# Gated attention and a ternary-weight gated feed-forward, in eight tiles

A Trainium2 kernel in raw Bass, and a series of changes to it. Each change is traced through the code, then its result is given.

The kernel runs one unrolled step loop on each engine, with the eight tiles 16 steps apart, and the tables `SUMS_AT`, `NORM_AT`, `FF_AT` and the late forms of the last two say at which step each stage of a tile is due. The tensor engine computes scores, transposes and feed-forward matmuls; the scalar engine exponentiates, casts and copies out of PSUM; the vector engine takes maxima, normalizes and multiplies; and Pool does attention sums and scaling for the early tiles. Three PSUM banks `sr` are handed out in the order of `RING`, and `ring_free` makes an entry wait for the consumer of the entry three places before it. Single buffers such as `xt` and `ht`, and two-deep ones such as `num`, `xn` and `z`, are passed on by counting semaphores, each wait naming the count that a tile should have produced. From `LATE_NORM` and `LATE` on, some Pool and scalar stages of a tile move to the vector engine.

## The inputs

The reference program's inputs, by name, type and shape:

~~~text
x: float32 [16, 64, 256]
ctx_2048: float32 [16, 64, 256]
g_xattn: float32 [1]
g_ffn: float32 [1]
L0_xattn_gamma: float32 []
L0_ffn_w_gate: float32 [1024, 256]
L0_ffn_w_up: float32 [1024, 256]
L0_ffn_w_down: float32 [256, 1024]
L0_ffn_ln_weight: float32 [1024]
~~~

## The kernel

This version passes the check below. Parts that the changes do not touch are left out, as marked.

~~~python
import concourse.bass as bass
from concourse import mybir
from contextlib import ExitStack
F32 = mybir.dt.float32
BF16 = mybir.dt.bfloat16
ALU = mybir.AluOpType
ACT = mybir.ActivationFunctionType
AX = mybir.AxisListType
P = 128
UNITS, ROWS, COLS = 16, 64, 256
TILES, DH = 8, 8
INNER = 1024
KC, IC = COLS // P, INNER // P
PER = UNITS
TOTAL = TILES * PER
SPAN = UNITS * COLS
HALF = SPAN // 2
LN_EPS, CLIP_EPS, RMS_EPS = 1e-5, 1e-5, 1e-6
QMAX = 127.0
ROUND = 1.5 * 2.0 ** 23
TWO_ONES = 1.0 + 0x3F80 / 2.0 ** 23
KROWS = 9 * DH
PAIRS = TILES // 2 - 1
DMA = 16
STACKS = 3
VBUFS = 3
LAG = 18
PR_BUFS = 3
LATE, LATE_NORM = 4, 5
EDGES = [0, 4] + list(range(8, TOTAL - 7, 8)) + [TOTAL - 4, TOTAL]
GROUPS = list(zip(EDGES[:-1], EDGES[1:]))
GROUP_OF = [next(h for h, (lo, hi) in enumerate(GROUPS) if lo <= n < hi) for n in range(TOTAL)]
ENDS = {hi: h for h, (lo, hi) in enumerate(GROUPS)}
SUMS_AT = {"copy0": 30, "copy1": 38, "sums": 39, "tokens": 42, "invert": 44, "inv_out": 45, "inv_in": 48, "attention": 51}
NORM_AT = {"mean": 54, "var": 55, "norm": 56, "max_x": 58, "scale_x": 59, "int_x": 61, "turn_x": 63, "copy_x": 64}
FF_AT = {"gu0": 66, "tanh0": 68, "z0": 70, "gu1": 74, "tanh1": 76, "z1": 78, "square": 81, "weigh": 79, "max_y": 83,
         "scale_y": 84, "int_y": 88, "turn_h": 93, "copy_h": 94, "down": 101, "result": 103}
LATE_NORM_AT = {"mean": 54, "norm": 56, "int_x": 58, "turn_x": 60, "copy_x": 61}
LATE_FF_AT = {"gu0": 66, "gu1": 67, "tanh0": 68, "z0": 70, "tanh1": 70, "sq0": 71, "z1": 72, "sq1": 73, "rms": 75,
              "scale_y": 78, "int_y": 80, "turn_h": 86, "copy_h": 87, "down": 89, "result": 91}
STEPS = PER * TILES + 90
def due(item, n):
    for t in range(TILES):
        for table in (SUMS_AT, LATE_NORM_AT if t >= LATE_NORM else NORM_AT, LATE_FF_AT if t >= LATE else FF_AT):
            if item in table and n == PER * t + table[item]:
                return t
    return None
def place(n):
    t, k = divmod(n, PER)
    return t, k // 8, (k // 4) % 2, k % 4
def unit_of(n):
    t, r, a, g = place(n)
    return 8 * r + 2 * g + a
def ring_order():
    order = []
    for n in range(STEPS):
        if n - 1 in ENDS:
            order.append(("turn", ENDS[n - 1]))
        if 0 <= n - LAG < TOTAL:
            order.append(("score", n - LAG))
        for item in ("down", "turn_x", "turn_h"):
            t = due(item, n)
            if t is not None:
                order += [("low", t), ("high", t)] if item == "turn_h" and t >= LATE else [(item, t)]
    return order
RING = ring_order()
SLOT = {who: i for i, who in enumerate(RING)}
def high_half(ap):
    return ap.bitcast(BF16).rearrange("p (n two) -> p n two", two=2)[:, :, 1]
def build(nc, xh_d, kh_d, vt_d, gx_d, gf_d, gamma_d, wg_d, wu_d, wd_d, lnw_d, scr_q, scr_k, scr_o, scr_i, out_d):
    ctx = ExitStack()
    with ctx:
        def sb(name, shape, dt):
            return ctx.enter_context(nc.sbuf_tensor(name, shape, dt))
        def ps(name, shape, dt):
            return ctx.enter_context(nc.psum_tensor(name, shape, dt))
        def sem(name):
            return ctx.enter_context(nc.semaphore(name))
        xh = sb("xh", [P, TILES, COLS], F32)
        kh = sb("kh", [P, TILES, COLS], F32)
        qf = sb("qf", [P, TILES, COLS], F32)
        rq = sb("rq", [P, 2, COLS], F32)
        rk = sb("rk", [P, 2, COLS], F32)
        qp = sb("qp", [P, TILES, 3, COLS], BF16)
        kp = sb("kp", [P, TILES, 3, COLS], BF16)
        qs = sb("qs", [P, STACKS, SPAN], BF16)
# ... lines 87 to 165 left out
        inv_out = [sem(f"inv_out{n}") for n in range(2)]; inv_in = [sem(f"inv_in{n}") for n in range(2)]
        att_done = sem("att_done"); finished = sem("finished")
        tanhed = sem("tanhed"); gated = sem("gated")
        w_abs = sem("w_abs"); w_summed = sem("w_summed"); w_stat = sem("w_stat")
# ... lines 170 to 183 left out
        def bank(kind, at):
            return sr[SLOT[kind, at] % 3]
        def halves_of(kind, at):
            return bank(kind, at)[:, :].bitcast(BF16).rearrange("p (c n) -> p c n", n=P)
        def shifts_in(h):
            return DMA * sum(1 if hi - lo == 8 else 2 for lo, hi in GROUPS[h % 2:h + 1:2])
        def group_rows(h):
            lo, hi = GROUPS[h]
            return 2 * (hi - lo)
        @block.sync
        def _(sp):
            out_v = out_d.rearrange("(u j d) n -> j d u n", u=UNITS, j=TILES)
            def load_xk(lo, hi, at):
                cols = slice(lo * COLS, hi * COLS)
                sp.dma_start(xh[:, lo:hi, :].rearrange("p t n -> p (t n)"), xh_d[:, cols]).then_inc(x_in[at], DMA)
                sp.dma_start(kh[:, lo:hi, :].rearrange("p t n -> p (t n)"), kh_d[:, cols]).then_inc(k_in[at], DMA)
            def q_to_dram(t):
                sp.dma_start(scr_q[t].rearrange("a d u c -> (d u) a c"), qp[:, t, :, :]).then_inc(q_out[t], DMA)
            def k_to_dram(t):
                scr = scr_k[t].rearrange("a d u c -> (d u) a c")
                sp.dma_start(scr[:, 0:3, :], kp[:, t, :, :]).then_inc(k_out[t], DMA)
                sp.dma_start(scr[:, 3:5, :], kp[:, t, 0:2, :]).then_inc(k_out[t], DMA)
            def load_keys(t, lo, hi, arrived):
                for r in range(3):
                    src = scr_k[t, r:r + 3].rearrange("a d u c -> (a d) (u c)")[:, lo:hi]
                    sp.dma_start(ks[r:KROWS:3, t % STACKS, lo:hi], src).then_inc(arrived, DMA)
            def load_queries(t):
                src = scr_q[t].rearrange("a d u c -> (a d) (u c)")
                sp.dma_start(qs[0:KROWS, t % STACKS, :], bass.AP(src.tensor, src.offset, [
                    [SPAN, 3 * DH], [0, 3], [1, SPAN]])).then_inc(stack_in[t % STACKS], DMA)
            def wait_parts(t):
                sp.wait_ge(q_out[t], DMA)
                sp.wait_ge(k_out[t], 2 * DMA)
            def next_stack(t):
                buf = t % STACKS
                wait_parts(t)
                if t >= STACKS:
                    sp.wait_ge(scored, PER * (t - STACKS + 1))
                    sp.dma_start(qs[KROWS:KROWS + 2, buf, :], qs[KROWS + 2:KROWS + 4, buf, :]).then_inc(stack_in[buf], DMA)
                else:
                    sp.wait_ge(k_ones, t + 1)
                    sp.wait_ge(q_zero, t + 1)
# ... lines 226 to 236 left out
            def shift_rows(h):
# ... lines 238 to 242 left out
                if hi - lo == 8:
                    sp.dma_start(row.rearrange("o (h q) -> o h q", q=P), mp[0:rows, h % 2, :]).then_inc(shift_in[h % 2], DMA)
                else:
                    row = row.rearrange("o (g k q) -> o g k q", g=4, q=P)
                    for c in range(KC):
                        sp.dma_start(row[:, :, 2 * a + c, :], mp[c:rows:2, h % 2, :]).then_inc(shift_in[h % 2], DMA)
            def sums_to_dram(t):
                sp.wait_ge(o_copied, 2 * t + 2)
                sp.dma_start(scr_o[t].rearrange("r p n -> p r n"), osb[:, t % 2, :, :]).then_inc(sums_out[t % 2], DMA)
            def sums_by_token(t):
                sp.wait_ge(sums_out[t % 2], DMA * (t // 2 + 1))
                if t >= 2:
                    sp.wait_ge(inverted, t - 1)
                    sp.wait_ge(finished, t - 1)
                src = scr_o[t]
                sp.dma_start(den[:, t % 2, :], bass.AP(src.tensor, src.offset + DH * COLS, [
# ... lines 259 to 261 left out
            def inv_to_dram(t):
                sp.wait_ge(inverted, t + 1)
                sp.dma_start(scr_i[t].rearrange("u d n -> d u n"), inv[:, t % 2, :]).then_inc(inv_out[t % 2], DMA)
            def inv_by_token(t):
                sp.wait_ge(inv_out[t % 2], DMA * (t // 2 + 1))
                if t >= 2:
                    sp.wait_ge(finished, t - 1)
                src = scr_i[t]
                sp.dma_start(invt[:, t % 2, :], bass.AP(src.tensor, src.offset, [
                    [0, DH], [COLS, UNITS], [1, COLS]])).then_inc(inv_in[t % 2], DMA)
            def store(t):
                sp.wait_ge(o_ready, t + 1)
                sp.dma_start(out_v[t], ot[:, t % 2, :]).then_inc(o_out[t % 2], DMA)
            def load_pair(pair):
                load_xk(2 + 2 * pair, 4 + 2 * pair, 2 + pair)
            def load_values(at, lo, hi):
                each = UNITS * DH
                sp.dma_start(vt[:, :, lo:hi, :, :].rearrange("p c j u d -> p c (j u d)"),
                             vt_d.rearrange("(c p) n -> p c n", p=P)[:, :, lo * each:hi * each]).then_inc(vt_in[at], DMA)
# ... lines 281 to 333 left out
        def _(pool):
            steps = [0]
            def step(ins):
                steps[0] += 1
                ins.then_inc(pool_step, 1)
                pool.wait_ge(pool_step, steps[0])
            def ones_rows(buf):
                nc.gpsimd.memset(ks[64:128, buf, :].bitcast(F32), TWO_ONES).then_inc(k_ones, 1)
                pool.wait_ge(k_ones, buf + 1)
            def rstd_q(lo, hi):
                pool.wait_ge(q_mean, hi)
                step(nc.gpsimd.tensor_scalar(ve[:, lo:hi], mv[:, lo:hi, 1], LN_EPS, None, ALU.add))
                nc.gpsimd.tensor_tensor(rs[:, lo:hi], ve[:, lo:hi], mhalf[:, 0:hi - lo], ALU.pow).then_inc(q_rstd, hi - lo)
# ... lines 347 to 367 left out
            def clear_values(buf):
                step(nc.gpsimd.memset(vw[:, buf, :, :, :, :], 0.0))
                for a in range(2):
                    step(nc.gpsimd.memset(vw[:, buf, a, :, :, 16 * a + 8:16 * a + 16], 1.0))
# ... lines 372 to 387 left out
            def fill_values(t):
                for a in range(2):
                    src = vt[:, :, t, :, :].rearrange("p c (g two) d -> p c g two d", two=2)[:, :, :, a, :]
                    nc.gpsimd.tensor_scalar(vw[:, t % VBUFS, a, :, :, 16 * a:16 * a + 8], src, cx[:, :], None,
                                            ALU.mult).then_inc(v_filled, 1)
# ... lines 393 to 405 left out
            def add_attention(t):
                pool.wait_ge(inv_in[t % 2], DMA * (t // 2 + 1))
                pool.wait_ge(num_in[t % 2], DMA * (t // 2 + 1))
                nc.gpsimd.tensor_tensor(num[:, t % 2, :], num[:, t % 2, :], invt[:, t % 2, :], ALU.mult).then_inc(att_done, 1)
                pool.wait_ge(att_done, t + 1)
                nc.gpsimd.tensor_tensor(xh[:, t, :], xh[:, t, :], num[:, t % 2, :], ALU.add).then_inc(finished, 1)
            def col(v, t):
                return v[:, t:t + 1]
            def norm_x(t):
                pool.wait_ge(a_mean, t + 1)
                step(nc.gpsimd.tensor_scalar(col(ve2, t), mv2[:, t, 1:2], LN_EPS, None, ALU.add))
                step(nc.gpsimd.tensor_tensor(col(rs2, t), col(ve2, t), mhalf[:, 0:1], ALU.pow))
                step(nc.gpsimd.tensor_scalar(col(nm2, t), mv2[:, t, 0:1], -1.0, None, ALU.mult))
                nc.gpsimd.tensor_scalar(xn[:, t % 2, :], xh[:, t, :], col(nm2, t), col(rs2, t),
                                        ALU.add, ALU.mult).then_inc(a_normed, 1)
            def rstd_x(t):
                pool.wait_ge(a_var, t - LATE_NORM + 1)
                nc.gpsimd.tensor_tensor(col(rs2, t), col(ve2, t), mhalf[:, 0:1], ALU.pow).then_inc(a_rstd, 1)
            def scales_x(t):
                nc.gpsimd.tensor_scalar(col(ghs, t), col(ams, t), wgh[:, 0:1], None, ALU.mult).then_inc(a_scaled, 1)
                step(nc.gpsimd.tensor_scalar(col(hsc, t), col(ams, t), col(ams, t), wgu[:, 0:1], ALU.mult, ALU.mult))
                nc.gpsimd.tensor_scalar(col(us2, t), col(hsc, t), col(hsc, t), 1.0 / INNER, ALU.mult, ALU.mult).then_inc(a_scaled, 1)
            def scale_x(t):
                pool.wait_ge(a_max, t + 1)
                step(nc.gpsimd.tensor_scalar(col(ams, t), col(am, t), CLIP_EPS, 1.0 / QMAX, ALU.max, ALU.mult))
                step(nc.gpsimd.tensor_tensor(col(asc, t), col(ams, t), mone[:, 0:1], ALU.pow))
                pool.wait_ge(a_normed, t + 1)
                nc.gpsimd.tensor_scalar(xn[:, t % 2, :], xn[:, t % 2, :], col(asc, t), ROUND, ALU.mult, ALU.add).then_inc(a_round, 1)
                scales_x(t)
            def late_scales_x(t):
                pool.wait_ge(a_clip, t - LATE_NORM + 1)
                scales_x(t)
            def weigh(t):
                pool.wait_ge(z_done, 2 * t + 2)
                if t >= 2:
                    pool.wait_ge(y_int, t - 1)
                nc.gpsimd.tensor_tensor(y[:, t % 2, :], z[:, t % 2, :], lnw[:, :], ALU.mult).then_inc(y_done, 1)
            def scale_y(t):
                pool.wait_ge(squared, t + 1)
                pool.wait_ge(a_scaled, 2 * t + 2)
# ... lines 446 to 454 left out
            def rstd_y(t):
                pool.wait_ge(y_var, t - LATE + 1)
                nc.gpsimd.tensor_tensor(col(rh, t), col(vh, t), mhalf[:, 0:1], ALU.pow).then_inc(y_rstd, 1)
            def cut_weight(n):
                pool.wait_ge(w_rounded, n + 1)
                nc.gpsimd.tensor_scalar(wf[:, n, :], wf[:, n, :], ROUND + 1.0, ROUND - 1.0, ALU.min, ALU.max).then_inc(w_cut, 1)
                pool.wait_ge(w_cut, n + 1)
                nc.gpsimd.tensor_scalar(wt[:, n, :], wf[:, n, :], -ROUND, 1.0, ALU.add, ALU.mult).then_inc(w_ready, 1)
            for n in range(3 * PER, STEPS):
                T, p = divmod(n, PER)
                if p == 0 and T < TILES:
                    pool.wait_ge(pv_done, 8 * (T - VBUFS + 1))
# ... lines 467 to 470 left out
                t = due("attention", n)
                if t is not None and t < LATE_NORM:
                    add_attention(t)
                t = due("norm", n)
                if t is not None:
                    if t < LATE_NORM:
                        norm_x(t)
                    else:
                        rstd_x(t)
                        late_scales_x(t)
                t = due("scale_x", n)
                if t is not None:
                    scale_x(t)
                t = due("weigh", n)
                if t is not None:
                    if t == 0:
                        pool.wait_ge(lnw_in, DMA)
                    weigh(t)
                t = due("scale_y", n)
                if t is not None:
                    if t < LATE:
                        scale_y(t)
                    else:
                        rstd_y(t)
        @block.scalar
        def _(act):
            def cast(dst, src, done):
                nc.scalar.activation(dst, src, ACT.Copy).then_inc(done, 1)
# ... lines 499 to 513 left out
            def key_pair(pair, part, done):
                two = slice(2 + 2 * pair, 4 + 2 * pair)
                k = kh[:, two, :].rearrange("p t n -> p (t n)")
                cast(kp[:, two, part, :], high_half(k).rearrange("p (t n) -> p t n", n=COLS), done)
            def query_pair(pair, part, done):
                two = slice(2 + 2 * pair, 4 + 2 * pair)
                q = qf[:, two, :].rearrange("p t n -> p (t n)")
                cast(qp[:, two, part, :], high_half(q).rearrange("p (t n) -> p t n", n=COLS), done)
# ... lines 522 to 525 left out
            def load_weight(n):
                chunks = (KC, KC, IC)[n]
                act.dma_start(wf[:, n, :].rearrange("p (c n) -> p c n", c=chunks), w_v[n]).then_inc(w_in[n], DMA)
            def first_parts(pair):
                act.wait_ge(k_in[2 + pair], DMA)
                key_pair(pair, 0, k1_cast)
                act.wait_ge(q_normed, 4 + 2 * pair)
                query_pair(pair, 0, q1_cast)
            def second_parts(pair):
                act.wait_ge(k1_left, 3 + pair)
                key_pair(pair, 1, k2_cast)
                act.wait_ge(q1_left, 3 + pair)
                query_pair(pair, 1, q2_cast)
# ... lines 539 to 545 left out
            def cast_maxima(h):
                rows = 2 * group_rows(h)
                act.wait_ge(max_turned, h + 1)
                if h >= 2:
                    act.wait_ge(shift_in[h % 2], shifts_in(h - 2))
                nc.scalar.activation(mp[0:rows, h % 2, :], halves_of("turn", h)[0:rows, 0, :], ACT.Copy).then_inc(max_cast, 1)
            def copy_sums(t, r):
                act.wait_ge(pv_done, 8 * t + 4 * r + 4)
                if t >= 2:
                    act.wait_ge(sums_out[t % 2], DMA * (t // 2))
                nc.scalar.activation(osb[:, t % 2, r, :], ob[:, r, :], ACT.Copy).then_inc(o_copied, 1)
            def sum_weight(n):
                act.wait_ge(w_in[n], DMA)
                nc.scalar.activation(wt[:, n, :], wf[:, n, :], ACT.Abs, accum_out=wsum[:, n:n + 1]).then_inc(w_abs, 1)
            def round_weight(n):
                act.wait_ge(w_stat, 2)
                nc.scalar.activation(wf[:, n, :], wf[:, n, :], ACT.Copy, scale=winv[:, n:n + 1], bias=ROUND).then_inc(w_rounded, 1)
            def int_x(t):
                act.wait_ge(a_round, t + 1)
                if t >= 1:
                    act.wait_ge(x_turned, t)
                nc.scalar.activation(xi[:, :], xn[:, t % 2, :], ACT.Copy, bias=-ROUND).then_inc(x_int, 1)
            def copy_xt(t):
                act.wait_ge(x_turned, t + 1)
                if t >= 1:
                    act.wait_ge(gu_done, 2 * t)
                nc.scalar.activation(xt[:, :, :], halves_of("turn_x", t)[:, 0:KC, :], ACT.Copy).then_inc(x_copied, 1)
            def tanh_gate(t, h):
                act.wait_ge(gu_done, 2 * t + h + 1)
                act.wait_ge(a_scaled, 2 * t + 1)
                if t >= 1:
                    act.wait_ge(z_done, 2 * (t - 1) + h + 1)
                gate = mb[0] if t >= LATE and h else gb
                if t == 0 and h == 0:
                    act.wait_ge(k3_done, 3)
                nc.scalar.activation(th[:, h, :], gate[:, :], ACT.Tanh, scale=ghs[:, t:t + 1]).then_inc(tanh_done, 1)
            def square_half(t, h):
                half = slice(h * 512, (h + 1) * 512)
                i = 2 * (t - LATE) + h
                act.wait_ge(z_done, 2 * t + h + 1)
                if i >= 1:
                    act.wait_ge(sq_half, i)
                else:
                    act.wait_ge(squared, LATE)
                nc.scalar.activation(sq[:, half], z[:, t % 2, half], ACT.Square, accum_out=ss2[:, t, h:h + 1]).then_inc(sq_half, 1)
            def square(t):
                act.wait_ge(z_done, 2 * t + 2)
                if t >= 1:
                    act.wait_ge(squared, t)
                nc.scalar.activation(sq[:, :], z[:, t % 2, :], ACT.Square, accum_out=ss[:, t:t + 1]).then_inc(squared, 1)
            def int_y(t):
                act.wait_ge(y_scaled, t + 1)
                if t >= 1:
                    act.wait_ge(h_turned, t)
                nc.scalar.activation(yi[:, :], y[:, t % 2, :], ACT.Copy, bias=-ROUND).then_inc(y_int, 1)
            def copy_ht(t):
                act.wait_ge(h_turned, t + 1)
                if t >= 1:
                    act.wait_ge(down_done, t)
                nc.scalar.activation(ht[:, :, :], halves_of("turn_h", t), ACT.Copy).then_inc(h_copied, 1)
            def int_low(t):
                i = t - LATE
                act.wait_ge(yr_half, 2 * i + 1)
                if i >= 1:
                    act.wait_ge(low_turned, i)
                else:
                    act.wait_ge(h_turned, LATE)
                nc.scalar.activation(yi[:, 0:512], y[:, t % 2, 0:512], ACT.Copy, bias=-ROUND).then_inc(yi_low, 1)
            def copy_low(t):
                act.wait_ge(low_turned, t - LATE + 1)
                act.wait_ge(down_done, t)
                nc.scalar.activation(ht[:, 0:IC // 2, :], halves_of("low", t)[:, 0:IC // 2, :], ACT.Copy).then_inc(low_copied, 1)
            for n in range(STEPS):
                if n - 2 in ENDS:
                    cast_maxima(ENDS[n - 2])
                t = due("copy_x", n)
                if t is not None:
                    copy_xt(t)
                t = due("copy_h", n)
                if t is not None:
                    if t < LATE:
                        copy_ht(t)
                    else:
                        copy_low(t)
                if 0 <= n - LAG < TOTAL:
                    exp(n - LAG)
                if n in (4, 11, 19):
                    first_parts((4, 11, 19).index(n))
                if n in (8, 16, 24):
                    second_parts(n // 8 - 1)
                if n in (20, 26, 32):
                    load_weight((n - 20) // 6)
                if n == 38:
                    act.dma_start(lnw[:, :], lnw_d.rearrange("(a n) -> a n", a=1).to_broadcast((P, INNER))).then_inc(lnw_in, DMA)
                if n in (40, 45, 50):
                    sum_weight((n - 40) // 5)
                if n in (53, 55, 57):
                    round_weight((n - 53) // 2)
                for r in range(2):
                    t = due(f"copy{r}", n)
                    if t is not None:
                        copy_sums(t, r)
                t = due("int_x", n)
                if t is not None:
                    int_x(t)
                for h in range(2):
                    t = due(f"tanh{h}", n)
                    if t is not None:
                        tanh_gate(t, h)
                    t = due(f"sq{h}", n)
                    if t is not None:
                        square_half(t, h)
                t = due("square", n)
                if t is not None:
                    square(t)
                t = due("int_y", n)
                if t is not None:
                    if t < LATE:
                        int_y(t)
                    else:
                        int_low(t)
        @block.vector
        def _(dve):
            def mean_q(t):
                nc.vector.bn_stats(stats[:, t, :], xh[:, t, :]).then_inc(q_stat, 1)
                dve.wait_ge(q_stat, t + 1)
                nc.vector.bn_aggr(mv[:, t, :], stats[:, t, :]).then_inc(q_mean, 1)
            def zero_rows(buf):
                nc.vector.memset(qs[64:128, buf, :].bitcast(F32), 0.0).then_inc(q_zero, 1)
            def split_q(t):
                dve.wait_ge(q_rstd, t + 1)
                nc.vector.tensor_scalar(qf[:, t, :], xh[:, t, :], mv[:, t, 0:1], rs[:, t:t + 1],
                                        ALU.subtract, ALU.mult).then_inc(q_normed, 1)
                dve.wait_ge(q_normed, t + 1)
                nc.vector.tensor_tensor(rq[:, t, :], qf[:, t, :], high_half(qf[:, t, :]), ALU.subtract).then_inc(q1_left, 1)
                dve.wait_ge(q1_left, t + 1)
                nc.vector.tensor_tensor(qp[:, t, 2, :], rq[:, t, :], high_half(rq[:, t, :]), ALU.subtract).then_inc(q3_done, 1)
            def split_k(t):
                nc.vector.tensor_tensor(rk[:, t, :], kh[:, t, :], high_half(kh[:, t, :]), ALU.subtract).then_inc(k1_left, 1)
                dve.wait_ge(k1_left, t + 1)
                nc.vector.tensor_tensor(kp[:, t, 2, :], rk[:, t, :], high_half(rk[:, t, :]), ALU.subtract).then_inc(k3_done, 1)
            zero_rows(0)
            dve.wait_ge(x_in[0], DMA)
            mean_q(0)
            dve.wait_ge(k_in[0], DMA)
            split_k(0)
            dve.wait_ge(x_in[1], DMA)
            mean_q(1)
            split_q(0)
            dve.wait_ge(k_in[1], DMA)
            split_k(1)
            split_q(1)
            zero_rows(1)
            def mean_pair(pair):
                dve.wait_ge(x_in[2 + pair], DMA)
                for t in (2 + 2 * pair, 3 + 2 * pair):
                    mean_q(t)
            mean_pair(0)
            zero_rows(2)
            def gate_values():
                dve.wait_ge(tanhed, 1)
                nc.vector.tensor_scalar(cx[:, :], tg[:, 0:1], gates[:, 2:3], None, ALU.mult).then_inc(gated, 1)
            def reduce(n):
                h = GROUP_OF[n]
                lo, hi = GROUPS[h]
                t, r, a, g = place(n)
                at = 2 * g + a if hi - lo == 8 else g
                if n == lo and h >= 2:
                    dve.wait_ge(max_split, h - 1)
# ... lines 715 to 721 left out
                    dve.wait_ge(max_turned, h - 1)
                parts = mxp[:, h % 2, :, :].rearrange("p n r -> p (n r)")
                nc.vector.tensor_copy(parts[:, 0:rows], mx[:, h % 2, 0:rows]).then_inc(max_high, 1)
                dve.wait_ge(max_high, h + 1)
                nc.vector.tensor_tensor(parts[:, rows:2 * rows], mx[:, h % 2, 0:rows], parts[:, 0:rows], ALU.subtract).then_inc(max_split, 1)
            def invert(t):
                dve.wait_ge(den_in[t % 2], DMA * (t // 2 + 1))
                if t >= 2:
                    dve.wait_ge(inv_out[t % 2], DMA * (t // 2))
                nc.vector.reciprocal(inv[:, t % 2, :], den[:, t % 2, :]).then_inc(inverted, 1)
            def weigh_means():
                dve.wait_ge(w_summed, 1)
                nc.vector.tensor_scalar(wmean[:, :], ub[:, 0:3], 1.0 / (COLS * INNER), CLIP_EPS, ALU.mult, ALU.max).then_inc(w_stat, 1)
                dve.wait_ge(w_stat, 1)
                nc.vector.reciprocal(winv[:, :], wmean[:, :]).then_inc(w_stat, 1)
                nc.vector.tensor_scalar(cd[:, :], wmean[:, 2:3], tg[:, 1:2], 1.0 / QMAX, ALU.mult, ALU.mult).then_inc(w_stat, 1)
                nc.vector.tensor_scalar(wgh[:, :], wmean[:, 0:1], 0.5, None, ALU.mult).then_inc(w_stat, 1)
                nc.vector.tensor_scalar(wgu[:, :], wmean[:, 0:1], wmean[:, 1:2], 0.5, ALU.mult, ALU.mult).then_inc(w_stat, 1)
            def mean_x(t):
                dve.wait_ge(finished, t + 1)
                nc.vector.bn_stats(st2[:, t, :], xh[:, t, :]).then_inc(a_stat, 1)
            def var_x(t):
                dve.wait_ge(a_stat, t + 1)
                nc.vector.bn_aggr(mv2[:, t, :], st2[:, t, :]).then_inc(a_mean, 1)
            def max_x(t):
                dve.wait_ge(a_normed, t + 1)
                nc.vector.tensor_reduce(am[:, t:t + 1], xn[:, t % 2, :], axis=AX.X, op=ALU.max,
                                        apply_absolute_value=True).then_inc(a_max, 1)
            def late_norm(t):
                i = t - LATE_NORM
                dve.wait_ge(a_mean, t + 1)
                nc.vector.tensor_scalar(ve2[:, t:t + 1], mv2[:, t, 1:2], LN_EPS, None, ALU.add).then_inc(a_var, 1)
            def late_scale_x(t):
                i = t - LATE_NORM
                dve.wait_ge(a_rstd, i + 1)
                nc.vector.tensor_scalar(xn[:, t % 2, :], xh[:, t, :], mv2[:, t, 0:1], rs2[:, t:t + 1],
                                        ALU.subtract, ALU.mult).then_inc(a_normed, 1)
                max_x(t)
                dve.wait_ge(a_max, t + 1)
                nc.vector.tensor_scalar(ams[:, t:t + 1], am[:, t:t + 1], CLIP_EPS, 1.0 / QMAX, ALU.max, ALU.mult).then_inc(a_clip, 1)
                dve.wait_ge(a_clip, i + 1)
                nc.vector.reciprocal(asc[:, t:t + 1], ams[:, t:t + 1]).then_inc(a_scale, 1)
                dve.wait_ge(a_scale, i + 1)
                nc.vector.tensor_scalar(xn[:, t % 2, :], xn[:, t % 2, :], asc[:, t:t + 1], ROUND, ALU.mult, ALU.add).then_inc(a_round, 1)
            def late_attention(t):
                dve.wait_ge(inv_in[t % 2], DMA * (t // 2 + 1))
                dve.wait_ge(num_in[t % 2], DMA * (t // 2 + 1))
                nc.vector.tensor_tensor(num[:, t % 2, :], num[:, t % 2, :], invt[:, t % 2, :], ALU.mult).then_inc(att_done, 1)
                dve.wait_ge(att_done, t + 1)
                nc.vector.tensor_tensor(xh[:, t, :], xh[:, t, :], num[:, t % 2, :], ALU.add).then_inc(finished, 1)
            def gate_up(t, h):
                gate, up = mb if t >= LATE and h else (gb, ub)
                half = slice(h * 512, (h + 1) * 512)
                dve.wait_ge(tanh_done, 2 * t + h + 1)
                nc.vector.scalar_tensor_tensor(out=th[:, h, :], in0=th[:, h, :], scalar=1.0, in1=gate[:, :],
                                               op0=ALU.add, op1=ALU.mult).then_inc(z_half, 1)
                dve.wait_ge(z_half, 2 * t + h + 1)
                if t >= 2 and h == 0:
                    if t - 2 < LATE:
                        dve.wait_ge(squared, t - 1)
                        dve.wait_ge(y_done, t - 1)
                    else:
                        dve.wait_ge(sq_half, 2 * (t - 1 - LATE))
                        dve.wait_ge(y_half, 2 * (t - 1 - LATE))
                nc.vector.tensor_tensor(z[:, t % 2, half], up[:, :], th[:, h, :], ALU.mult).then_inc(z_done, 1)
            def late_weigh(t, h):
                half = slice(h * 512, (h + 1) * 512)
                i = 2 * (t - LATE) + h
                if i == 0:
                    dve.wait_ge(lnw_in, DMA)
                if h == 0:
                    if t - 2 < LATE:
                        dve.wait_ge(y_int, t - 1)
                    else:
                        dve.wait_ge(yi_low, t - 1 - LATE)
                        dve.wait_ge(yi_high, t - 1 - LATE)
                dve.wait_ge(z_done, 2 * t + h + 1)
                nc.vector.tensor_tensor(y[:, t % 2, half], z[:, t % 2, half], lnw[:, half], ALU.mult).then_inc(y_half, 1)
                dve.wait_ge(y_half, i + 1)
                nc.vector.tensor_reduce(ym2[:, t, h:h + 1], y[:, t % 2, half], axis=AX.X, op=ALU.max,
                                        apply_absolute_value=True).then_inc(ym_half, 1)
            steps = [LATE]
            def step(ins):
                steps[0] += 1
                ins.then_inc(y_step, 1)
                dve.wait_ge(y_step, steps[0])
            def late_rms(t):
                def col(v):
                    return v[:, t:t + 1]
                dve.wait_ge(sq_half, 2 * (t - LATE) + 2)
                dve.wait_ge(a_scaled, 2 * t + 2)
# ... lines 813 to 816 left out
            def late_scale_y(t):
                def col(v):
                    return v[:, t:t + 1]
# ... lines 820 to 830 left out
                if i >= 1:
                    dve.wait_ge(high_turned, i)
                else:
                    dve.wait_ge(h_turned, LATE)
                nc.vector.tensor_scalar(yi[:, 512:INNER], y[:, t % 2, 512:INNER], -ROUND, None, ALU.add).then_inc(yi_high, 1)
            def copy_high(t):
                dve.wait_ge(high_turned, t - LATE + 1)
                dve.wait_ge(down_done, t)
                nc.vector.tensor_copy(ht[:, IC // 2:IC, :], halves_of("high", t)[:, 0:IC // 2, :]).then_inc(high_copied, 1)
            def max_y(t):
                dve.wait_ge(y_done, t + 1)
                nc.vector.tensor_reduce(ym[:, t:t + 1], y[:, t % 2, :], axis=AX.X, op=ALU.max,
                                        apply_absolute_value=True).then_inc(y_max, 1)
            def result(t):
                dve.wait_ge(down_done, t + 1)
                if t >= 2:
                    dve.wait_ge(o_out[t % 2], DMA * (t // 2))
                dve.wait_ge(y_step, min(t + 1, LATE) if t < LATE else LATE + 7 * (t - LATE + 1))
                nc.vector.scalar_tensor_tensor(out=ot[:, t % 2, :], in0=bank("down", t)[:, 0:COLS], scalar=osc[:, t:t + 1], in1=xh[:, t, :],
                                               op0=ALU.mult, op1=ALU.add).then_inc(o_ready, 1)
            for n in range(STEPS):
                if n < TOTAL:
                    reduce(n)
# ... lines 854 to 864 left out
                t = due("attention", n)
                if t is not None and t >= LATE_NORM:
                    late_attention(t)
                t = due("mean", n)
                if t is not None:
                    mean_x(t)
                    if t >= LATE_NORM:
                        var_x(t)
                        late_norm(t)
                t = due("var", n)
                if t is not None:
                    var_x(t)
                t = due("norm", n)
                if t is not None and t >= LATE_NORM:
                    late_scale_x(t)
                t = due("max_x", n)
                if t is not None:
                    max_x(t)
                for h in range(2):
                    t = due(f"z{h}", n)
                    if t is not None:
                        gate_up(t, h)
                        if t >= LATE:
                            late_weigh(t, h)
                t = due("max_y", n)
                if t is not None:
                    max_y(t)
                t = due("rms", n)
                if t is not None:
                    late_rms(t)
                t = due("scale_y", n)
                if t is not None and t >= LATE:
                    late_scale_y(t)
                t = due("copy_h", n)
                if t is not None and t >= LATE:
                    copy_high(t)
                t = due("result", n)
                if t is not None:
                    result(t)
        @block.tensor
        def _(pe):
            def ring_free(who):
                i = SLOT[who] - 3
                if i >= 0:
# ... lines 909 to 911 left out
                    elif kind == "turn":
                        pe.wait_ge(max_cast, at + 1)
                    elif kind == "turn_x":
                        pe.wait_ge(x_copied, at + 1)
                    elif kind == "turn_h":
                        pe.wait_ge(h_copied, at + 1)
                    elif kind == "low":
                        pe.wait_ge(low_copied, at - LATE + 1)
                    elif kind == "high":
                        pe.wait_ge(high_copied, at - LATE + 1)
                    else:
                        pe.wait_ge(o_ready, at + 1)
            def score_for_max(n):
                t, u = n // PER, unit_of(n)
                if n == 0:
                    pe.wait_ge(early_in, 4 * DMA)
                elif n == PER // 2 or (n % PER == 0):
                    pe.wait_ge(stack_in[t % STACKS], DMA * (4 + 5 * (t // STACKS)))
                if n >= 2:
# ... lines 931 to 936 left out
            def turn_maxima(h):
                rows = 2 * group_rows(h)
                pe.wait_ge(max_split, h + 1)
                ring_free(("turn", h))
                parts = mxp[:, h % 2, :, :].rearrange("p n r -> p (n r)")
                nc.tensor.transpose(halves_of("turn", h)[0:rows, 0, :], parts[:, 0:rows], identb[:, :]).then_inc(max_turned, 1)
            def score(m):
                t, u, h = m // PER, unit_of(m), GROUP_OF[m]
                if m == GROUPS[h][0]:
                    pe.wait_ge(shift_in[h % 2], shifts_in(h))
# ... lines 947 to 964 left out
            def sum_weights():
                pe.wait_ge(w_abs, 3)
                nc.tensor.matmul(ub[:, 0:3], ones[:, :], wsum[:, :], start=True, stop=True).then_inc(w_summed, 1)
            def turn_x(t):
                pe.wait_ge(x_int, t + 1)
                ring_free(("turn_x", t))
                for c in range(KC):
                    mm = nc.tensor.transpose(halves_of("turn_x", t)[:, c, :], xi[:, c * P:(c + 1) * P], identb[:, :])
                mm.then_inc(x_turned, 1)
            def gate_up(t, h):
                gate, up = mb if t >= LATE and h else (gb, ub)
                if h == 0:
                    pe.wait_ge(x_copied, t + 1)
# ... lines 978 to 980 left out
                if t < LATE or h == 0:
                    pe.wait_ge(z_done, 2 * t - 1 if t > LATE else 2 * t + h)
                elif t == LATE:
                    pe.wait_ge(max_taken, TOTAL)
                else:
                    pe.wait_ge(z_done, 2 * t)
                for out, w in ((gate, wgt), (up, wut)):
# ... lines 988 to 990 left out
                mm.then_inc(gu_done, 1)
            def turn_h(t):
                pe.wait_ge(y_int, t + 1)
                ring_free(("turn_h", t))
                for c in range(IC):
                    mm = nc.tensor.transpose(halves_of("turn_h", t)[:, c, :], yi[:, c * P:(c + 1) * P], identb[:, :])
                mm.then_inc(h_turned, 1)
            def turn_half(t, kind, ready, done):
                first = 0 if kind == "low" else IC // 2
                pe.wait_ge(ready, t - LATE + 1)
                ring_free((kind, t))
                for c in range(IC // 2):
                    at = (first + c) * P
                    mm = nc.tensor.transpose(halves_of(kind, t)[:, c, :], yi[:, at:at + P], identb[:, :])
                mm.then_inc(done, 1)
            def down(t):
                ring_free(("down", t))
                if t == 0:
                    pe.wait_ge(w_ready, 3)
                for c in range(IC):
# ... lines 1011 to 1014 left out
                    elif t >= LATE and c == IC // 2:
                        pe.wait_ge(high_copied, t - LATE + 1)
                    mm = nc.tensor.matmul(bank("down", t)[:, 0:COLS], ht[:, c, :], wdt[:, c, :], start=(c == 0), stop=(c == IC - 1))
                mm.then_inc(down_done, 1)
            pe.wait_ge(consts, 1)
            for n in range(STEPS):
                if n < TOTAL:
                    score_for_max(n)
# ... lines 1023 to 1053 left out
def kernel(**inputs):
# ... lines 1055 to 1058 left out
    def by_head_row(t):
        return t.reshape(UNITS, TILES, DH, COLS).transpose(2, 0, 1, 3).reshape(P, TILES * COLS)
# ... lines 1061 to 1074 left out
    args = [nc.dram_tensor(k, v.shape, mybir.dt.from_np(v.dtype), kind="ExternalInput").ap() for k, v in arrays.items()]
    scratch = [nc.dram_tensor("scr_q", (TILES, 3, DH, UNITS, COLS), BF16, kind="Internal").ap(),
               nc.dram_tensor("scr_k", (TILES, 5, DH, UNITS, COLS), BF16, kind="Internal").ap(),
               nc.dram_tensor("scr_o", (TILES, 2, P, COLS), F32, kind="Internal").ap(),
               nc.dram_tensor("scr_i", (TILES, UNITS, DH, COLS // DH), F32, kind="Internal").ap()]
    out = nc.dram_tensor("out_x", (UNITS * ROWS, COLS), F32, kind="ExternalOutput").ap()
# ... lines 1081 to 1084 left out
~~~

## The check

Each version is built for the chip and then run in the instruction-level simulator with its race detector on. The run must end, and the outputs must be finite and agree with the reference within bounds. A version can fail by a data race (a PSUM bank conflict among them), a semaphore race, a deadlock, NaN or inf, wrong values, a read of memory that it has not written, or a refusal by the build. The simulator fills memory that was never written with NaN and refuses most reads of bytes that still belong to an earlier tile.

## Change 1, to the kernel above

~~~diff
--- before.py
+++ after.py
@@ -648,6 +648,9 @@
                 t = due("int_x", n)
                 if t is not None:
                     int_x(t)
+                t = due("copy_x", n)
+                if t is not None:
+                    copy_xt(t)
                 for h in range(2):
                     t = due(f"tanh{h}", n)
                     if t is not None:
~~~

The change adds a second `copy_xt(t)` call to the scalar engine's step loop, after `int_x` and in the same step as the first. Two things are to be checked: whether each `x_copied` count that `gate_up` and `ring_free` wait for stands for the tile they mean, and whether every write of `xt` is ordered against the matmuls of `gate_up` that read it.

`copy_xt(t)` ends with `.then_inc(x_copied, 1)`, so two calls bring `x_copied` to 2 for tile 0 and to 2t + 2 for tile t. `gate_up(t, 0)` waits with `pe.wait_ge(x_copied, t + 1)`; for tile 1 that is 2, which tile 0's second call already supplies. `ring_free` uses `pe.wait_ge(x_copied, at + 1)`, so the first call alone gives tile 0's bank back while the second has still to read it. The counts no longer name their tiles.

Both calls for tile 0 stand in step 64 and write all of `xt[:, :, :]`. Each waits for `x_turned` at 1, met before the first call, and with t = 0 neither has the `gu_done` wait. Neither waits for `x_copied`. The Trainium skill's page "ScalarE: Activation LUTs" states that back-to-back ACTIVATEs overlap, so issue order does not finish one write before the next begins.

The two writes of `xt` race at step 64, before tile 1's count is used at step 82. `gate_up(0, 0)` can also read during the second write.

Verdict: it fails with a data race.

Result: the version failed with a data race.

~~~text
RaceCondition: Single-core race (core 0)
WRITE(xt) without proper synchronization with prior op WRITE(xt) which is Activation instruction #94, but this WRITE is only synchronized with Activation instructions through #91.
Prior Instruction I-895 : ACT Activation wait:S[x_turned]>=1 out=[dt.bfloat16@xt_set:[[256, 128], [1, 256]]] in=[dt.bfloat16@sr_0_set:[[1024, 128], [1, 256]], 0, 1, 0] func=ActivationFunctionType.Copy  update:S[x_copied]++1
Current Instruction I-899 : ACT Activation wait:S[x_turned]>=1 out=[dt.bfloat16@xt_set:[[256, 128], [1, 256]]] in=[dt.bfloat16@sr_0_set:[[1024, 128], [1, 256]], 0, 1, 0] func=ActivationFunctionType.Copy  update:S[x_copied]++1
~~~

## Change 2, to the kernel above

~~~diff
--- before.py
+++ after.py
@@ -664,6 +664,12 @@
                         int_y(t)
                     else:
                         int_low(t)
+                t = due("copy_h", n)
+                if t is not None:
+                    if t < LATE:
+                        copy_ht(t)
+                    else:
+                        copy_low(t)
         @block.vector
         def _(dve):
             def mean_q(t):
~~~

The change adds a second dispatch of `copy_h` at the end of the scalar engine's step, calling `copy_ht` or `copy_low` again for the same tile. Two things are to be checked: whether every write of `ht` is ordered against the matmuls of `down` that read it, and whether the `h_copied` and `low_copied` counts still match the tile each waiter means.

`copy_h` of tile 0 is due at step 94, and `copy_ht(0)` now stands in that step twice. Each call writes all of `ht[:, :, :]` and waits for `h_turned` at 1; the wait on `down_done` starts with tile 1. From there `act.wait_ge(down_done, t)` covers the preceding tile's matmuls, but the second call asks for the same t and so does not wait for `down(t)`, which raises the count to t + 1. The pair itself has no wait on `h_copied` between its writes. The Trainium skill's page "ScalarE: Activation LUTs" has back-to-back ACTIVATEs overlapping, so the queue's order does not finish one write before the next begins. The two writes of `ht` race at step 94.

`h_copied` rises by 2 per early tile and `low_copied` by 2 per late one. `ring_free` asks for `at + 1` and `at - LATE + 1`: tile 1's 2 is supplied by tile 0, and tile 5's 2 by tile 4. That second fault comes later, since tile 1 is transposed only at step 109.

Verdict: it fails with a data race.

Result: the version failed with a data race.

~~~text
RaceCondition: Single-core race (core 0)
WRITE(ht) without proper synchronization with prior op WRITE(ht) which is Activation instruction #141, but this WRITE is only synchronized with Activation instructions through #137.
Prior Instruction I-1013 : ACT Activation wait:S[h_turned]>=1 out=[dt.bfloat16@ht_set:[[1024, 128], [1, 1024]]] in=[dt.bfloat16@sr_0_set:[[1024, 128], [1, 1024]], 0, 1, 0] func=ActivationFunctionType.Copy  update:S[h_copied]++1
Current Instruction I-1021 : ACT Activation wait:S[h_turned]>=1 out=[dt.bfloat16@ht_set:[[1024, 128], [1, 1024]]] in=[dt.bfloat16@sr_0_set:[[1024, 128], [1, 1024]], 0, 1, 0] func=ActivationFunctionType.Copy  update:S[h_copied]++1
~~~

## Change 3, to the kernel above

~~~diff
--- before.py
+++ after.py
@@ -32,13 +32,13 @@
 GROUP_OF = [next(h for h, (lo, hi) in enumerate(GROUPS) if lo <= n < hi) for n in range(TOTAL)]
 ENDS = {hi: h for h, (lo, hi) in enumerate(GROUPS)}
 SUMS_AT = {"copy0": 30, "copy1": 38, "sums": 39, "tokens": 42, "invert": 44, "inv_out": 45, "inv_in": 48, "attention": 51}
-NORM_AT = {"mean": 54, "var": 55, "norm": 56, "max_x": 58, "scale_x": 59, "int_x": 61, "turn_x": 63, "copy_x": 64}
-FF_AT = {"gu0": 66, "tanh0": 68, "z0": 70, "gu1": 74, "tanh1": 76, "z1": 78, "square": 81, "weigh": 79, "max_y": 83,
-         "scale_y": 84, "int_y": 88, "turn_h": 93, "copy_h": 94, "down": 101, "result": 103}
-LATE_NORM_AT = {"mean": 54, "norm": 56, "int_x": 58, "turn_x": 60, "copy_x": 61}
-LATE_FF_AT = {"gu0": 66, "gu1": 67, "tanh0": 68, "z0": 70, "tanh1": 70, "sq0": 71, "z1": 72, "sq1": 73, "rms": 75,
-              "scale_y": 78, "int_y": 80, "turn_h": 86, "copy_h": 87, "down": 89, "result": 91}
-STEPS = PER * TILES + 90
+NORM_AT = {"mean": 102, "var": 103, "norm": 104, "max_x": 106, "scale_x": 107, "int_x": 109, "turn_x": 111, "copy_x": 112}
+FF_AT = {"gu0": 114, "tanh0": 116, "z0": 118, "gu1": 122, "tanh1": 124, "z1": 126, "square": 129, "weigh": 127, "max_y": 131,
+         "scale_y": 132, "int_y": 136, "turn_h": 141, "copy_h": 142, "down": 149, "result": 151}
+LATE_NORM_AT = {"mean": 102, "norm": 104, "int_x": 106, "turn_x": 108, "copy_x": 109}
+LATE_FF_AT = {"gu0": 114, "gu1": 115, "tanh0": 116, "z0": 118, "tanh1": 118, "sq0": 119, "z1": 120, "sq1": 121, "rms": 123,
+              "scale_y": 126, "int_y": 128, "turn_h": 134, "copy_h": 135, "down": 137, "result": 139}
+STEPS = PER * TILES + 140
 def due(item, n):
     for t in range(TILES):
         for table in (SUMS_AT, LATE_NORM_AT if t >= LATE_NORM else NORM_AT, LATE_FF_AT if t >= LATE else FF_AT):
@@ -764,6 +764,7 @@
                 dve.wait_ge(a_scale, i + 1)
                 nc.vector.tensor_scalar(xn[:, t % 2, :], xn[:, t % 2, :], asc[:, t:t + 1], ROUND, ALU.mult, ALU.add).then_inc(a_round, 1)
             def late_attention(t):
+                dve.wait_ge(finished, t)
                 dve.wait_ge(inv_in[t % 2], DMA * (t // 2 + 1))
                 dve.wait_ge(num_in[t % 2], DMA * (t // 2 + 1))
                 nc.vector.tensor_tensor(num[:, t % 2, :], num[:, t % 2, :], invt[:, t % 2, :], ALU.mult).then_inc(att_done, 1)
~~~

The change moves the second normalization and the feed-forward stages 48 steps later, raises `STEPS`, and makes `late_attention` wait for `finished` to reach `t`. Two things are to be checked: whether the new order of `RING` lets every `ring_free` wait be met without a cycle between engines, and whether the increments of `finished` from the Pool and Vector engines arrive in tile order.

`RING` is built from the same `due` as the step loops, so the slots follow the shift. `turn_x` of tile 0 falls at step 111 and its copy at 112; the entry three places on, score 95, falls at 113. `turn_h` of tile 0 is copied at 142, ahead of `turn_x` of tile 2 at 143. Scores end at step 145; after them the closest case is `down(4)` at 201 behind `result(3)` at 199. Each ring wait points to an earlier step, and those consumers wait for tensor work of their own step or an earlier one, so no circle closes.

`add_attention` brings `finished` to 5 at Pool step 115. Of what Pool needs of the vector engine on the way, `var` and `max_x` of tile 0 and `invert(4)` stand at vector steps 103, 106 and 108. `late_attention(5)` at step 131 waits for 5, so its increments of `att_done` and `finished` follow Pool's fifth add, although `mean_x(4)` now stands at 166. Tiles 6 and 7 wait for 6 and 7, which the preceding tile's add on the vector engine raises. The order holds.

Verdict: it passes the check.

Result: the version passed the check.
